# A change to a kernel

A Trainium2 kernel in raw Bass. Each change is traced through the code before it is run; then its result is given, and at the end why.

## The inputs

From the reference program:

~~~python
kernel_name = 'mk_xattn_seq_d1_seqx_r8_1af5b7'
_drawn_inputs = setup_inputs
def setup_inputs(seed: int=0):
    np.random.seed(seed)
    _w = jnp.asarray
    def _rec_inputs():
        import jax
        import jax.numpy as jnp
        _rk = jax.random.key(seed)
        x = -0.0002928 + 1 * jax.random.normal(jax.random.fold_in(_rk, 1), (16, 100, 128), jnp.float32)
        _lenS = 100 - jax.random.randint(jax.random.fold_in(_rk, 7), (16,), 0, max(1, 100 // 4) + 1, jnp.int32)
        _lenS2 = 1444 - jax.random.randint(jax.random.fold_in(_rk, 8), (16,), 0, max(1, 1444 // 4) + 1, jnp.int32)
        _ctx_1024P = jax.random.normal(jax.random.fold_in(_rk, 11), (16, 16, 128), jnp.float32)
        _ctx_1024c = jax.random.dirichlet(jax.random.fold_in(_rk, 511), 0.3 * jnp.ones((16,), jnp.float32), (16, 1444))
        _ctx_1024t = jnp.einsum('bsk,bkd->bsd', _ctx_1024c, _ctx_1024P)
        _ctx_1024t = _ctx_1024t * jax.lax.rsqrt(jnp.mean(jnp.square(_ctx_1024t)) + 1e-12) * 0.953939
        ctx_1024 = -1.39393e-06 + 0.999914 * (_ctx_1024t + 0.3 * jax.random.normal(jax.random.fold_in(_rk, 611), (16, 1444, 128), jnp.float32))
        return (x, ctx_1024)
    x, ctx_1024 = _rec_inputs()
    def _L0_xattn_setup():
        import jax, jax.numpy as jnp
        import numpy as np
        NUM_HEADS = 16
        NEG = jnp.float32(-2 ** 32 + 1)
        key = jax.random.key(seed)
        ks = jax.random.split(key, 6)
        B, S, D = (2, 256, 128)
        init = (2.0 / (D + D)) ** 0.5
        return {'queries': jax.random.normal(ks[0], (B, S, D), jnp.float32), 'keys': jax.random.normal(ks[1], (B, S, D), jnp.float32), 'values': jax.random.normal(ks[2], (B, S, D), jnp.float32), 'Wq': jax.random.normal(ks[3], (D, D), jnp.float32) * init, 'bq': jnp.zeros((D,), jnp.float32), 'Wk': jax.random.normal(ks[4], (D, D), jnp.float32) * init, 'bk': jnp.zeros((D,), jnp.float32), 'Wv': jax.random.normal(ks[5], (D, D), jnp.float32) * init, 'bv': jnp.zeros((D,), jnp.float32)}
    _L0_xattn_all = _L0_xattn_setup()
    _L0_xattn_in = {k: v for k, v in _L0_xattn_all.items() if k in ('Wq', 'bq', 'Wk', 'bk', 'Wv', 'bv')}
    del _L0_xattn_all
    return {'x': x, 'ctx_1024': ctx_1024, 'L0_xattn_Wq': _L0_xattn_in['Wq'], 'L0_xattn_bq': _L0_xattn_in['bq'], 'L0_xattn_Wk': _L0_xattn_in['Wk'], 'L0_xattn_bk': _L0_xattn_in['bk'], 'L0_xattn_Wv': _L0_xattn_in['Wv'], 'L0_xattn_bv': _L0_xattn_in['bv']}
def setup_inputs(seed=0):
    import zlib
    import numpy as np
    out = dict(_drawn_inputs(seed))
    spreads = {'L0_xattn_bq': (0.0, 0.8), 'L0_xattn_bk': (0.0, 2.0), 'L0_xattn_bv': (0.0, 0.1)}
    factors = {}
    for name, (base, spread) in spreads.items():
        noise = np.random.default_rng([zlib.crc32(name.encode()), seed]).standard_normal(out[name].shape)
        drawn = base * np.exp(spread * noise) if base else spread * noise
        out[name] = jnp.asarray(drawn.astype(out[name].dtype))
    for name, factor in factors.items():
        out[name] = (out[name] * factor).astype(out[name].dtype)
    return out
~~~

## The kernel

This version passes the check below. Parts that the changes do not touch are left out, as marked.

~~~python
from contextlib import ExitStack
import concourse.bass as bass
from concourse import mybir
F32 = mybir.dt.float32
F32R = mybir.dt.float32r
I32 = mybir.dt.int32
ALU = mybir.AluOpType
ACT = mybir.ActivationFunctionType
AX = mybir.AxisListType
P = 128
BANK = 512
SLOTS = 4
HEADS = 16
QUAD = 4
PAIR = 2
VCOLS = 32
TILE = 128
SCORE_SLOTS = 3
PROB_SLOTS = 8
LEAD = 2
BOUND_LIMIT = 60.0
DEN_FLOOR = 1e-30
WARM_UPS = 9
NEG = float(2 ** 32)
def attention(
    nc: bass.Bass,
# ... lines 27 to 36 left out
):
    B, SQ, D = x.shape
    SK = ctxT.shape[2]
    DH = D // HEADS
    SCALE = 1.0 / DH ** 0.5
    KT = -(-SK // P)
    SKP = KT * P
    QUADS = HEADS // QUAD
    PAIRS = HEADS // PAIR
    HALVES = 2
    HALF_PAIRS = PAIRS // HALVES
    HALF_QUADS = QUADS // HALVES
    UNITS = KT * HALVES
    TILES = P // TILE
    TILE_HEADS = QUAD // TILES
    TCOLS = TILE_HEADS * SQ
    QCOLS = QUAD * SQ
    PCOLS = PAIR * SQ
    VW = D + 1
    VGROUP = 3
    VGROUPS = KT // VGROUP
    KCHUNKS = SKP // BANK
    QB = 4
    QGROUPS = B // QB
    assert D == P and DH * QUAD == 32 and VGROUP * VW <= BANK and HALF_PAIRS * VCOLS == P
    assert UNITS % SCORE_SLOTS == 0 and UNITS % PROB_SLOTS == 0 and B % 2 == 0 and B % QB == 0
    assert LEAD * HALF_QUADS == VGROUPS
    assert QB * SQ <= BANK and 2 * QB * SQ <= SK and QGROUPS <= QUADS and QCOLS <= BANK and HALVES * PCOLS <= BANK
    KPIECES = 2
    Q_BANKS = (0, 5, 6, 7)
    K_BANKS = (1, 2, 3)
    V_BANKS = (0, 1, 2, 3)
    Q_SPREAD_BANK = 4
    K_SPREAD_BANKS = (4, 5, 6, 7)
    assert SLOTS * DH == 32 and TILES in (1, HALF_QUADS) and HALF_QUADS * QCOLS == HALF_PAIRS * PCOLS
    REPLICAS = SLOTS * QUADS
    Q_HIGH, Q_LOW, K_HIGH, K_LOW = range(4)
    ctx = ExitStack()
    with ctx:
        def sb(name, shape, dt=F32):
            return ctx.enter_context(nc.sbuf_tensor(name, shape, dt))
        def sem(name):
            return ctx.enter_context(nc.semaphore(name))
# ... lines 80 to 82 left out
        wk_mixed = sb("wk_mixed", [P, D])
# ... lines 84 to 91 left out
        keyT = sb("keyT", [P, 2, SKP])
        queryT = sb("queryT", [P, B * SQ])
        query_rep = sb("query_rep", [P, QUADS, B * SQ], F32R)
        query_bd = sb("query_bd", [P, 2, QUADS, TCOLS], F32R)
# ... lines 96 to 99 left out
        k_parts = sb("k_parts", [P, 2, QUADS, SKP], F32R)
# ... lines 101 to 105 left out
        probs = sb("probs", [P, PROB_SLOTS, HALF_QUADS, QCOLS])
# ... lines 107 to 131 left out
        psum = ctx.enter_context(nc.psum_tensor("psum", [P, SCORE_SLOTS * HALF_QUADS + 2, BANK], F32))
        scores_ps = psum[:, 0:SCORE_SLOTS * HALF_QUADS, :].rearrange("p (a b) c -> p a b c", b=HALF_QUADS)
        o_ps = psum[:, SCORE_SLOTS * HALF_QUADS, :]
        work_ps = psum[:, SCORE_SLOTS * HALF_QUADS + 1, :]
# ... lines 136 to 163 left out
        first_projected = sem("first_projected")
        first_evacuated = sem("first_evacuated")
        work_filled = sem("work_filled")
# ... lines 167 to 179 left out
        o_copied = sem("o_copied")
# ... lines 181 to 207 left out
        FIRST_WORKS = KCHUNKS + VGROUPS + KCHUNKS
        WORKS = VGROUPS + 1 + KCHUNKS
        def works_before(b):
            if isinstance(b, int) and b == 0:
                return 0
            skipped = KCHUNKS if isinstance(b, int) and b == B - 1 else 0
            return FIRST_WORKS + WORKS * (b - 1) - skipped
        def pairs_loop(eng, first, last, body):
            with nc.Fori(0, (last - first) // 2, engines=[eng.engine], hint_back_edge=True) as i:
                for k in range(2):
                    body(first + k + 2 * i, (first + k) % 2)
        def general_path(eng, body, after=lambda: None):
            eng.wait_ge(path_chosen, 1)
            passed = eng.value_load(bounded[0:1, 0:1], min_val=0, max_val=B)
            with eng.If(passed < B):
                with nc.Fori(0, B, engines=[eng.engine]) as b:
                    body(b)
                after()
        def row(ap, b):
            return ap[b] if isinstance(b, int) else ap[bass.ds(b, 1)].rearrange("a p n -> (a p) n")
        def x_rows(b):
            return x_sb[:, b, :] if isinstance(b, int) else x_sb[:, bass.ds(b, 1), :].rearrange("q a d -> q (a d)")
        block = ctx.enter_context(nc.Block())
        @block.sync
        def _(sp):
            def load_keys(b, parity):
                sp.dma_start(keyT[:, parity, 0:SK], row(ctxT, b)).then_inc(key_loaded[parity], 16)
            def replicate(parity, source, slots):
                for t in range(QUADS):
                    for s in slots:
                        sp.dma_start(k_parts[s:P:SLOTS, parity, t, 0:SK].bitcast(F32),
                                     source[t:P:QUADS, :].bitcast(F32)).then_inc(k_replicated, 16)
            def spread_keys(b, parity):
                sp.wait_ge(k_high_ready, b + 1)
                replicate(parity, k_high, (0, 2))
                sp.wait_ge(k_low_ready, b + 1)
                replicate(parity, k_low, (1, 3))
            def store(b):
                sp.wait_ge(out_ready, b + 1)
                sp.dma_start(row(out, b), x_rows(b)).then_inc(out_stored, 16)
            sp.dma_start(wk_sb[:], Wk).then_inc(wk_loaded, 16)
            for c in range(KCHUNKS):
                end = min((c + 1) * BANK, SK)
                sp.dma_start(keyT[:, 0, c * BANK:end], ctxT[0][:, c * BANK:end]
                             ).then_inc(first_keys_loaded[c], 16)
            sp.dma_start(wv_sb[:, 0:D], Wv).then_inc(wv_loaded, 16)
            sp.dma_start(bv_sb[:], bv.to_broadcast([P, D])).then_inc(wv_loaded, 16)
            load_keys(1, 1)
            sp.dma_start(x_sb[:], x.rearrange("b q d -> q b d")).then_inc(x_loaded, 16)
            for ready, count, source, slots in ((q_relued, 2 * QGROUPS, q_high, (0, 1)), (q_split, 3, q_low, (2, 3))):
                sp.wait_ge(ready, count)
                for t in range(QUADS):
                    for n in slots:
                        sp.dma_start(
                            query_rep[n:P:SLOTS, t, :].rearrange("p (g n) -> p g n", n=QB * SQ).bitcast(F32),
                            source[t:P:QUADS].bitcast(F32)).then_inc(q_replicated, 16)
            sp.wait_ge(first_evacuated, KCHUNKS + VGROUPS)
            load_keys(2, 0)
            sp.wait_ge(first_q_selected, 1)
            sp.wait_ge(q_replicated, 16 * REPLICAS)
            spread_keys(1, 1)
            sp.wait_ge(work_filled, KCHUNKS + VGROUPS)
            load_keys(3, 1)
            sp.wait_ge(scores_ready, UNITS)
            spread_keys(2, 0)
            def batch(b, parity, load=True, spread=True):
                if load:
                    sp.wait_ge(work_filled, works_before(b) + WORKS - 1)
                    load_keys(b + 3, 1 - parity)
                store(b - 1)
                if spread:
                    sp.wait_ge(scores_ready, UNITS * (b + 1))
                    spread_keys(b + 2, parity)
            pairs_loop(sp, 1, B - 3, batch)
            batch(B - 3, (B - 3) % 2, load=False)
            store(B - 3)
            store(B - 2)
            store(B - 1)
            sp.wait_ge(out_stored, 16 * B)
            def general(b):
                sp.dma_start(x_rows(b), row(x, b)).then_inc(g_loaded, 16)
                sp.dma_start(keyT[:, 0, 0:SK], row(ctxT, b)).then_inc(g_loaded, 16)
                sp.wait_ge(g_out_made, b + 1)
                sp.dma_start(row(out, b), g_out[:]).then_inc(g_stored, 16)
            general_path(sp, general, lambda: sp.wait_ge(g_stored, 16 * B))
        @block.gpsimd
        def _(pool):
# ... lines 295 to 310 left out
            pool.wait_ge(mask_step, 1 + QUAD)
            nc.gpsimd.memset(keyT[:, :, SK:SKP], 0.0).then_inc(pads_zeroed, 1)
            nc.gpsimd.memset(wv_sb[:, D:VW], 1.0).then_inc(pads_zeroed, 1)
            nc.gpsimd.memset(ident[:], 0.0).then_inc(ident_ready, 1)
# ... lines 315 to 318 left out
            nc.gpsimd.memset(values[:, 0, :, :, PAIR * DH + 1:], 0.0).then_inc(values_zeroed, 1)
            nc.gpsimd.memset(k_parts[:, :, :, SK:SKP].bitcast(F32), 0.0).then_inc(pads_zeroed, 1)
            pool.wait_ge(q_projected, QGROUPS)
            nc.gpsimd.memset(values[:, 1, :, :, PAIR * DH + 1:], 0.0).then_inc(values_zeroed, 1)
        @block.scalar
        def _(act):
# ... lines 325 to 333 left out
            def relu_queries(g):
                act.wait_ge(q_projected, g + 1)
                for target in (queryT[:, g * QB * SQ:(g + 1) * QB * SQ], q_high[:, g, :]):
                    nc.scalar.activation(target, psum[:, Q_BANKS[g], 0:QB * SQ], ACT.Relu, bias=bq_sb[:]
                                         ).then_inc(q_relued, 1)
# ... lines 339 to 356 left out
            def batch(b, parity):
                for u in range(UNITS):
                    act.wait_ge(scores_ready, UNITS * b + u + 1)
                    if not isinstance(b, int) or b > 0 or u >= PROB_SLOTS:
                        act.wait_ge(pv_done, UNITS * b + u + 1 - PROB_SLOTS)
                    nc.scalar.activation(probs[:, u % PROB_SLOTS], scores_ps[:, u % SCORE_SLOTS, :, 0:QCOLS],
                                         ACT.Exp, scale=SCALE).then_inc(probs_ready, 1)
# ... lines 364 to 366 left out
            def general(b):
                with nc.Fori(0, HEADS, engines=[act.engine]) as h:
                    n = b * HEADS + h
                    act.wait_ge(g_masked, 4 * n + 4)
                    nc.scalar.activation(g_scores[:, 0:SK], g_scores[:, 0:SK], ACT.Exp, bias=g_stat[:, 1:2],
                                         accum_out=g_stat[:, 2:3]).then_inc(g_exped, 1)
            general_path(act, general)
        @block.tensor
        def _(pe):
            def work(index):
                if not isinstance(index, int) or index > 0:
                    pe.wait_ge(work_free, index)
            def project_keys(bank, parity, c, part, parts):
                end = min((c + 1) * BANK, SK)
                step = BANK // parts
                at, to = c * BANK + part * step, min(c * BANK + (part + 1) * step, end)
                return nc.tensor.matmul(bank[:, at - c * BANK:to - c * BANK], wk_mixed[:], keyT[:, parity, at:to],
                                        start=True, stop=True)
            def project_values(bank, parity, g, n):
                kt = g * VGROUP + n
                return nc.tensor.matmul(bank[:, n * VW:(n + 1) * VW], keyT[:, parity, kt * P:(kt + 1) * P],
                                        wv_sb[:], start=True, stop=True)
            def transpose_outputs():
                for n in range(HALVES * PAIR):
                    mm = nc.tensor.transpose(work_ps[0:SQ, n * P:(n + 1) * P], o_sb[:, n * SQ:(n + 1) * SQ],
                                             ident[:])
                return mm
            def prepare(b, parity, k, piece, index):
                if k == 0 and piece == 0:
                    pe.wait_ge(key_loaded[parity], 8 * (b - parity) + 16 * parity)
                if piece == 0:
                    work(index)
                if k < KCHUNKS:
                    mm = project_keys(work_ps, parity, k, piece, KPIECES)
                else:
                    mm = project_values(work_ps, parity, k - KCHUNKS, piece)
                if piece == (KPIECES if k < KCHUNKS else VGROUP) - 1:
                    mm.then_inc(work_filled, 1)
            def scores(b, parity, u):
                kt, half = divmod(u, HALVES)
                if isinstance(b, int) and b == 0:
                    if u == 0:
                        pe.wait_ge(first_k_spread, QUADS)
                        pe.wait_ge(first_q_spread, TILE_HEADS)
                    elif u == LEAD:
                        pe.wait_ge(first_k_spread, KCHUNKS * QUADS)
                elif u == 0:
                    pe.wait_ge(k_replicated, 16 * REPLICAS * b)
                    pe.wait_ge(qbd_ready, b)
                if not isinstance(b, int) or b > 0 or u >= SCORE_SLOTS:
                    pe.wait_ge(probs_ready, UNITS * b + u + 1 - SCORE_SLOTS)
                for n in range(HALF_QUADS):
                    t = half * HALF_QUADS + n
                    mm = nc.tensor.matmul(scores_ps[:, u % SCORE_SLOTS, n, 0:QCOLS],
                                          k_parts[:, parity, t, kt * P:(kt + 1) * P],
                                          query_bd[:, parity, t, :], start=True, stop=True)
                mm.then_inc(scores_ready, 1)
            def value_products(b, parity, u):
                kt, half = divmod(u, HALVES)
                if u == 0:
                    pe.wait_ge(v_ready, (KT + 1) * (b + 1))
                    if not isinstance(b, int) or b > 0:
                        pe.wait_ge(o_copied, b)
                pe.wait_ge(probs_ready, UNITS * b + u + 1)
                for c in range(HALF_PAIRS):
                    n, off = divmod(c * PCOLS, QCOLS)
                    mm = nc.tensor.matmul(
                        o_ps[c * VCOLS:(c + 1) * VCOLS, half * PCOLS:(half + 1) * PCOLS],
                        values[:, parity, kt, half * HALF_PAIRS + c, :],
                        probs[:, u % PROB_SLOTS, n, off:off + PCOLS],
                        start=(u == 0), stop=(kt == KT - 1), skip_group_check=True)
                mm.then_inc(pv_done, 1)
            OUTPUTS, NEXT, AFTER = (-1, 0, 0), 1, 2
            K, V = 0, KCHUNKS
            def key_pieces(k, ahead):
                return tuple((k, piece, ahead) for piece in range(KPIECES))
            def value_pieces(k):
                return tuple(((k, piece, NEXT),) for piece in range(VGROUP))
            FIRST_SIDE_WORK = (
                ((), key_pieces(K, NEXT), (), key_pieces(K + 1, NEXT), (), key_pieces(K + 2, NEXT), ()),
                ((), *value_pieces(V), (), (), ()),
                ((), *value_pieces(V + 1), (), *value_pieces(V + 2)[:2]),
                (value_pieces(V + 2)[2], (), *value_pieces(V + 3), key_pieces(K, AFTER),
                 key_pieces(K + 1, AFTER) + key_pieces(K + 2, AFTER)),
            )
            SIDE_WORK = (
                ((), *value_pieces(V), (), (OUTPUTS,), ()),
                ((), *value_pieces(V + 1), (), (), key_pieces(K, AFTER)),
                ((), *value_pieces(V + 2), (), (), key_pieces(K + 1, AFTER)),
                ((), *value_pieces(V + 3), (), (), key_pieces(K + 2, AFTER)),
            )
            GROUP = UNITS // len(SIDE_WORK)
            assert GROUP * len(SIDE_WORK) == UNITS and GROUP <= PROB_SLOTS and GROUP + 1 == len(SIDE_WORK[0])
            def batch(b, parity, first=False, last=False, keys=True):
                used = works_before(b)
                side = FIRST_SIDE_WORK if first else SIDE_WORK
                def side_work(steps):
                    nonlocal used
                    for step in steps:
                        k, piece, ahead = step
                        if step == OUTPUTS:
                            work(used)
                            pe.wait_ge(o_copied, b)
                            transpose_outputs().then_inc(work_filled, 1)
                            used = used + 1
                        elif not last and (keys or ahead == NEXT):
                            prepare(b + ahead, (parity + ahead) % 2, k, piece, used)
                            if piece == (KPIECES if k < KCHUNKS else VGROUP) - 1:
                                used = used + 1
                size = GROUP // 2 if last else GROUP
                for start in range(0, UNITS, size):
                    for u in range(start, start + size):
                        group, n = divmod(u, GROUP)
                        if n == 0:
                            side_work(side[group][0])
                        if u + LEAD < UNITS:
                            scores(b, parity, u + LEAD)
                        elif not last:
                            scores(b + 1, 1 - parity, u + LEAD - UNITS)
                        side_work(side[group][1 + n])
                    if last and start == UNITS // 2:
                        check_batches(used)
                    if last and start == UNITS // 2 + size:
                        count_batches()
                    for u in range(start, start + size):
                        value_products(b, parity, u)
                return used
            def check_batches(used):
                pe.wait_ge(selectors_ready, 1)
                work(used)
                pe.wait_ge(bound_made, B)
                nc.tensor.matmul(work_ps[0:B, 0:HEADS], bound_terms[:], head_sum[:], start=True, stop=True)
                pe.wait_ge(kept_counted, B)
                nc.tensor.matmul(work_ps[0:B, HEADS:HEADS + 1], kept_keys[:], ones[:, 0:1],
                                 start=True, stop=True).then_inc(checks_summed, 1)
            def count_batches():
                pe.wait_ge(check_step, 4)
                nc.tensor.matmul(work_ps[0:1, 0:1], batch_checks[:, 3:4], ones[0:B, 0:1],
                                 start=True, stop=True).then_inc(checks_summed, 1)
            def project_queries(g):
                nc.tensor.matmul(psum[:, Q_BANKS[g], 0:QB * SQ], wq_mixed[:], xT_sb[:, g * QB * SQ:(g + 1) * QB * SQ],
                                 start=True, stop=True).then_inc(q_projected, 1)
            def first_scores(u):
                pe.wait_ge(first_evacuated, KCHUNKS + (u + 1) * HALF_QUADS)
                scores(0, 0, u)
            def select(bank, t, high, low, high_kind, low_kind):
                nc.tensor.matmul(bank, selectors[:, t, high_kind], high, start=True, stop=False)
                return nc.tensor.matmul(bank, selectors[:, t, low_kind], low, start=False, stop=True)
            pe.wait_ge(ones_ready, 1)
            for _ in range(WARM_UPS):
                nc.tensor.matmul(psum[:, Q_SPREAD_BANK, 0:P], ones[:], ones[:], start=True, stop=True)
            pe.wait_ge(wq_permuted, 1)
            pe.wait_ge(first_xT_loaded, 16)
            project_queries(0)
            pe.wait_ge(wk_permuted, 1)
            for c in range(KCHUNKS):
                pe.wait_ge(first_keys_loaded[c], 16)
                project_keys(psum[:, K_BANKS[c], :], 0, c, 0, 1).then_inc(first_projected, 1)
            pe.wait_ge(selecting, 5 + QUADS)
            pe.wait_ge(q_split, 1)
            for t in range(QUADS):
                mm = select(psum[:, Q_SPREAD_BANK, t * SQ:(t + 1) * SQ], t, q_high[:, 0, 0:SQ], q_low[:, 0, 0:SQ],
                            Q_HIGH, Q_LOW)
            mm.then_inc(first_q_selected, 1)
            pe.wait_ge(xT_loaded, 16)
            for g in range(1, QGROUPS):
# ... lines 533 to 536 left out
            for g in range(VGROUPS):
                if g > 0:
                    pe.wait_ge(first_evacuated, g)
                for n in range(VGROUP):
                    mm = project_values(psum[:, V_BANKS[g], :], 0, g, n)
                mm.then_inc(first_projected, 1)
            for c in range(KCHUNKS):
                end = min((c + 1) * BANK, SK)
# ... lines 545 to 548 left out
                for t in range(QUADS):
# ... lines 550 to 555 left out
                    select(psum[:, K_SPREAD_BANKS[t], 0:end - c * BANK], t, k_high[:, c * BANK:end],
                           k_low[:, c * BANK:end], K_HIGH, K_LOW).then_inc(first_k_selected, 1)
                if c == KCHUNKS - 2:
                    first_scores(0)
# ... lines 560 to 568 left out
            pe.wait_ge(path_chosen, 1)
            pe.wait_ge(o_copied, B)
            transpose_outputs().then_inc(work_filled, 1)
            def general(b):
                pe.wait_ge(g_loaded, 32 * (b + 1))
                for c in range(KCHUNKS):
                    nc.tensor.matmul(psum[:, c, :], wk_mixed[:], keyT[:, 0, c * BANK:(c + 1) * BANK],
                                     start=True, stop=True)
                    nc.tensor.matmul(psum[:, KCHUNKS + c, :], ones[:], keyT[:, 0, c * BANK:(c + 1) * BANK],
                                     start=True, stop=True).then_inc(g_projected, 1)
                pe.wait_ge(g_keys_made, 3 * (b + 1))
                for kt in range(KT):
                    c, n = divmod(kt, BANK // P)
                    nc.tensor.matmul(psum[:, c, n * P:(n + 1) * P], keyT[:, 0, kt * P:(kt + 1) * P],
                                     wv_sb[:, 0:D], start=True, stop=True).then_inc(g_values_projected, 1)
                with nc.Fori(0, HEADS, engines=[pe.engine]) as h:
                    n = b * HEADS + h
                    pe.wait_ge(g_prepared, 2 * (b + 1))
                    pe.wait_ge(g_query_made, n + 1)
                    for c in range(KCHUNKS):
                        mm = nc.tensor.matmul(psum[0:SQ, c, :], g_query, g_keys[:, c * BANK:(c + 1) * BANK],
                                              start=True, stop=True)
                    mm.then_inc(g_scored, 1)
                    pe.wait_ge(g_exped, n + 1)
                    for kt in range(KT):
                        c, m = divmod(kt, BANK // P)
                        mm = nc.tensor.transpose(psum[:, KCHUNKS + c, m * P:m * P + SQ],
                                                 g_scores[:, kt * P:(kt + 1) * P], ident[0:SQ, 0:SQ])
                    mm.then_inc(g_transposed, 1)
                    pe.wait_ge(g_copied, n + 1)
                    for kt in range(KT):
                        mm = nc.tensor.matmul(work_ps[0:SQ, 0:DH], g_probsT[:, kt, 0:SQ],
                                              g_values[:, kt, bass.ds(h * DH, DH)],
                                              start=(kt == 0), stop=(kt == KT - 1))
                    mm.then_inc(g_summed, 1)
            general_path(pe, general)
        @block.vector
        def _(dve):
            v = nc.vector
            def read_keys(b, c, index, before=True):
                end = min((c + 1) * BANK, SK)
                filled, free, bank = (work_filled, work_free, work_ps) if before else \
                    (first_projected, first_evacuated, psum[:, K_BANKS[c], :])
                if c == 0 and before:
                    dve.wait_ge(k_high_ready, b)
                    dve.wait_ge(k_cent_ready, b)
                dve.wait_ge(filled, index + 1)
                v.tensor_scalar(k_raw[:, c * BANK:end], bank[:, 0:end - c * BANK], bk_sb[:], None,
                                ALU.add, ALU.max, accum_out=k_chunk_max[:, c:c + 1]).then_inc(free, 1)
            def max_keys(b, parity, used, before=True):
                dve.wait_ge(work_free if before else first_evacuated, used)
                v.tensor_reduce(k_max[:, parity:parity + 1], k_chunk_max[:], AX.X, ALU.max).then_inc(k_max_ready, 1)
                dve.wait_ge(k_max_ready, 2 * b + 1)
                v.tensor_scalar(k_max[:, parity:parity + 1], k_max[:, parity:parity + 1], 0.0, None, ALU.max
                                ).then_inc(k_max_ready, 1)
                dve.wait_ge(k_max_ready, 2 * b + 2)
            def center_keys(target, parity, done):
                v.tensor_scalar(target[:, 0:SK], k_raw[:, 0:SK], 0.0, k_max[:, parity:parity + 1], ALU.max, ALU.subtract
                                ).then_inc(done, 1)
            def low_keys(done, at=slice(0, SK)):
                v.tensor_tensor(k_low[:, at], k_cent[:, at], k_high[:, at].bitcast(F32), ALU.subtract
                                ).then_inc(done, 1)
            def bound_scores(b, parity):
                at = slice(b, b + 1) if isinstance(b, int) else bass.ds(b, 1)
                v.tensor_tensor(bound_terms[:, at], k_max[:, parity:parity + 1], q_max[:, at], ALU.mult
                                ).then_inc(bound_made, 1)
            def finish_values(b, parity, g, index, before=True):
                rows = slice(g * VGROUP, (g + 1) * VGROUP)
                filled, free, bank = (work_filled, work_free, work_ps) if before else \
                    (first_projected, first_evacuated, psum[:, V_BANKS[g], :])
                dve.wait_ge(filled, index + 1)
                work = bank[:, 0:VGROUP * VW].rearrange("p (n w) -> p n w", w=VW)
                v.tensor_scalar(keep[:, rows], work[:, :, D], 0.0, None, ALU.not_equal).then_inc(keep_ready, 1)
                v.tensor_tensor(v_biased[:, g % 2], work[:, :, 0:D],
                                bv_sb[:].unsqueeze(1).to_broadcast([P, VGROUP, D]), ALU.add
                                ).then_inc(free, 1)
                dve.wait_ge(keep_ready, VGROUPS * b + g + 1)
                dve.wait_ge(free, index + 1)
                for n in range(VGROUP):
                    kt = g * VGROUP + n
                    v.tensor_scalar(values[:, parity, kt, :, 0:PAIR * DH],
                                    v_biased[:, g % 2, n].rearrange("p (a w) -> p a w", w=PAIR * DH),
                                    0.0, keep[:, kt:kt + 1], ALU.max, ALU.mult).then_inc(v_ready, 1)
            def finish_keep(b, parity):
                v.tensor_copy(values[:, parity, :, :, PAIR * DH],
                              keep[:].unsqueeze(2).to_broadcast([P, KT, PAIRS])).then_inc(v_ready, 1)
                at = slice(b, b + 1) if isinstance(b, int) else bass.ds(b, 1)
                v.tensor_reduce(kept_keys[:, at], keep[:], AX.X, ALU.add).then_inc(kept_counted, 1)
            def spread_queries(b, parity):
                src = query_rep[:, :, b * SQ:(b + 1) * SQ] if isinstance(b, int) else \
                    query_rep[:, :, bass.ds(b * SQ, SQ)]
                for t in range(QUADS):
                    ins = v.tensor_tensor(
                        query_bd[:, parity, t, :].rearrange("p (h q) -> p h q", h=TILE_HEADS),
                        src[:, t].bitcast(F32).unsqueeze(1).to_broadcast([P, TILE_HEADS, SQ]),
                        blockmask[:].unsqueeze(2).to_broadcast([P, TILE_HEADS, SQ]), ALU.mult)
                ins.then_inc(qbd_ready, 1)
            def copy_outputs(b):
                dve.wait_ge(pv_done, UNITS * (b + 1))
                v.tensor_copy(o_sb[:], o_ps[:, 0:HALVES * PCOLS]).then_inc(o_copied, 1)
            def finish_outputs(b, index):
                dve.wait_ge(work_filled, index + 1)
                t = work_ps[0:SQ, :].rearrange("q (rj c w) -> q rj c w", c=HALF_PAIRS, w=VCOLS)
                v.tensor_scalar(inv_den[:], t[:, :, :, PAIR * DH], DEN_FLOOR, None, ALU.max).then_inc(den_read, 1)
                dve.wait_ge(den_read, b + 1)
                v.reciprocal(inv_den[:], inv_den[:]).then_inc(den_inverted, 1)
                dve.wait_ge(den_inverted, b + 1)
                o = o_norm[:].rearrange("q (r c j d) -> q r c j d", r=HALVES, c=HALF_PAIRS, j=PAIR)
                t = work_ps[0:SQ, :].rearrange("q (r j c w) -> q r j c w", r=HALVES, j=PAIR, w=VCOLS)
                i = inv_den[:].rearrange("q (r j) c -> q r j c", j=PAIR)
                for j, done in ((0, o_half_normed), (1, work_free)):
                    v.tensor_tensor(o[:, :, :, j, :], t[:, :, j, :, j * DH:(j + 1) * DH],
                                    i[:, :, j, :].unsqueeze(3).to_broadcast([SQ, HALVES, HALF_PAIRS, DH]),
                                    ALU.mult).then_inc(done, 1)
                dve.wait_ge(o_half_normed, b + 1)
                dve.wait_ge(work_free, index + 1)
                at = slice(b, b + 1) if isinstance(b, int) else bass.ds(b, 1)
                v.scalar_tensor_tensor(out=x_rows(b), in0=o_norm[:], scalar=q_mask[:, at], in1=x_rows(b),
                                       op0=ALU.mult, op1=ALU.add).then_inc(out_ready, 1)
            def split_keys(b, parity, used):
                max_keys(b, parity, used)
                if isinstance(b, int) and b == 1:
                    dve.wait_ge(first_k_selected, KCHUNKS * QUADS)
                else:
                    dve.wait_ge(k_replicated, 16 * REPLICAS * (b - 1))
                center_keys(k_high, parity, k_high_ready)
                center_keys(k_cent, parity, k_cent_ready)
                dve.wait_ge(k_high_ready, b + 1)
                dve.wait_ge(k_cent_ready, b + 1)
                low_keys(k_low_ready)
            def first_batch():
                for c in range(KCHUNKS):
                    read_keys(1, c, c)
                split_keys(1, 1, KCHUNKS)
                dve.wait_ge(values_zeroed, 2)
                used = KCHUNKS
                finish_values(1, 1, 0, used)
                dve.wait_ge(mask_step, 1 + QUAD)
                dve.wait_ge(q_replicated, 16 * REPLICAS)
                spread_queries(1, 1)
                for g in range(1, VGROUPS):
# ... lines 710 to 719 left out
            def batch(b, parity, last=False, keys=True):
                used = works_before(b)
                copy_outputs(b - 1)
                if last:
                    finish_outputs(b - 1, used)
                    return used + 1
                finish_values(b + 1, 1 - parity, 0, used)
                finish_outputs(b - 1, used + 1)
                used = used + 2
                for g in range(1, VGROUPS):
                    finish_values(b + 1, 1 - parity, g, used)
                    used = used + 1
                    if g == VGROUPS - 1:
                        finish_keep(b + 1, 1 - parity)
                        spread_queries(b + 1, 1 - parity)
                        bound_scores(b + 1, 1 - parity)
                    if keys:
                        read_keys(b + 2, g - 1, used)
                        used = used + 1
                if keys:
                    split_keys(b + 2, parity, used)
            def mask_queries():
                dve.wait_ge(x_loaded, 16)
                v.tensor_reduce(q_sum[:], x_sb[:], AX.X, ALU.add).then_inc(q_masked, 1)
                dve.wait_ge(q_masked, 2)
                v.tensor_scalar(q_mask[:], q_sum[:], 0.0, None, ALU.not_equal).then_inc(q_masked, 1)
                dve.wait_ge(q_masked, 3)
            def max_queries():
                v.tensor_reduce(q_max[:], queryT[:].rearrange("p (b q) -> p b q", b=B), AX.X, ALU.max
                                ).then_inc(q_masked, 1)
                dve.wait_ge(q_masked, 1)
            def low_queries(groups, at):
                relued = queryT[:].rearrange("p (g n) -> p g n", n=QB * SQ)
                v.tensor_tensor(q_low[:, groups, at], relued[:, groups, at], q_high[:, groups, at].bitcast(F32),
                                ALU.subtract).then_inc(q_split, 1)
            def mix_columns(target, source, done):
                v.tensor_copy(target[:].rearrange("d (i t) -> d i t", t=QUADS),
                              source[:].rearrange("d (t i) -> d i t", t=QUADS)).then_inc(done, 1)
# ... lines 758 to 791 left out
            dve.wait_ge(checks_summed, 1)
            v.tensor_reduce(batch_checks[:, 0:1], work_ps[0:B, 0:HEADS], AX.X, ALU.max).then_inc(check_step, 1)
            v.tensor_scalar(batch_checks[:, 2:3], work_ps[0:B, HEADS:HEADS + 1], 0.5, None, ALU.is_ge
                            ).then_inc(check_step, 1)
# ... lines 796 to 801 left out
            dve.wait_ge(checks_summed, 2)
            v.tensor_copy(bounded[:], work_ps[0:1, 0:1]).then_inc(path_chosen, 1)
            copy_outputs(B - 1)
            finish_outputs(B - 1, used)
            def flat(ap, parts=P):
                return ap.rearrange("p (c n) -> p c n", n=BANK)
            def general(b):
# ... lines 809 to 859 left out
def kernel(**inputs):
# ... lines 861 to 876 left out
    args = [nc.dram_tensor(f"in_{name}", value.shape, mybir.dt.from_np(value.dtype), kind="ExternalInput").ap()
            for name, value in arrays.items()]
    args.append(nc.dram_tensor("out", a["x"].shape, F32, kind="ExternalOutput").ap())
# ... lines 880 to 883 left out
~~~

## The check

Each version is built for the chip and then run in the instruction-level simulator with its race detector on. The run must end, and the outputs must be finite and agree with the reference within bounds. A version can fail by a data race, a semaphore race, a deadlock, NaN or inf, wrong values, a read of memory that it has not written, or a refusal by the build. The simulator fills memory that was never written with NaN and refuses most reads of bytes that still belong to an earlier tile.

## Change 1, to the kernel above

~~~diff
--- before.py
+++ after.py
@@ -14,10 +14,10 @@
 QUAD = 4
 PAIR = 2
 VCOLS = 32
-TILE = 128
+TILE = 64
 SCORE_SLOTS = 3
-PROB_SLOTS = 8
-LEAD = 2
+PROB_SLOTS = 6
+LEAD = 3
 BOUND_LIMIT = 60.0
 DEN_FLOOR = 1e-30
 WARM_UPS = 9
@@ -60,9 +60,11 @@
     QGROUPS = B // QB
     assert D == P and DH * QUAD == 32 and VGROUP * VW <= BANK and HALF_PAIRS * VCOLS == P
     assert UNITS % SCORE_SLOTS == 0 and UNITS % PROB_SLOTS == 0 and B % 2 == 0 and B % QB == 0
-    assert LEAD * HALF_QUADS == VGROUPS
+    assert LEAD == SCORE_SLOTS and UNITS % LEAD == 0
     assert QB * SQ <= BANK and 2 * QB * SQ <= SK and QGROUPS <= QUADS and QCOLS <= BANK and HALVES * PCOLS <= BANK
-    KPIECES = 2
+    EARLY_UNITS = VGROUPS // HALF_QUADS
+    CYCLE = LEAD
+    CYCLES = UNITS // CYCLE
     Q_BANKS = (0, 5, 6, 7)
     K_BANKS = (1, 2, 3)
     V_BANKS = (0, 1, 2, 3)
@@ -272,12 +274,12 @@
             spread_keys(2, 0)
             def batch(b, parity, load=True, spread=True):
                 if load:
-                    sp.wait_ge(work_filled, works_before(b) + WORKS - 1)
+                    sp.wait_ge(work_filled, works_before(b) + VGROUPS)
                     load_keys(b + 3, 1 - parity)
-                store(b - 1)
                 if spread:
                     sp.wait_ge(scores_ready, UNITS * (b + 1))
                     spread_keys(b + 2, parity)
+                store(b - 1)
             pairs_loop(sp, 1, B - 3, batch)
             batch(B - 3, (B - 3) % 2, load=False)
             store(B - 3)
@@ -376,11 +378,9 @@
             def work(index):
                 if not isinstance(index, int) or index > 0:
                     pe.wait_ge(work_free, index)
-            def project_keys(bank, parity, c, part, parts):
+            def project_keys(bank, parity, c):
                 end = min((c + 1) * BANK, SK)
-                step = BANK // parts
-                at, to = c * BANK + part * step, min(c * BANK + (part + 1) * step, end)
-                return nc.tensor.matmul(bank[:, at - c * BANK:to - c * BANK], wk_mixed[:], keyT[:, parity, at:to],
+                return nc.tensor.matmul(bank[:, 0:end - c * BANK], wk_mixed[:], keyT[:, parity, c * BANK:end],
                                         start=True, stop=True)
             def project_values(bank, parity, g, n):
                 kt = g * VGROUP + n
@@ -391,24 +391,23 @@
                     mm = nc.tensor.transpose(work_ps[0:SQ, n * P:(n + 1) * P], o_sb[:, n * SQ:(n + 1) * SQ],
                                              ident[:])
                 return mm
-            def prepare(b, parity, k, piece, index):
-                if k == 0 and piece == 0:
+            def prepare(b, parity, k, index):
+                if k == 0:
                     pe.wait_ge(key_loaded[parity], 8 * (b - parity) + 16 * parity)
-                if piece == 0:
-                    work(index)
+                work(index)
                 if k < KCHUNKS:
-                    mm = project_keys(work_ps, parity, k, piece, KPIECES)
+                    mm = project_keys(work_ps, parity, k)
                 else:
-                    mm = project_values(work_ps, parity, k - KCHUNKS, piece)
-                if piece == (KPIECES if k < KCHUNKS else VGROUP) - 1:
-                    mm.then_inc(work_filled, 1)
+                    for n in range(VGROUP):
+                        mm = project_values(work_ps, parity, k - KCHUNKS, n)
+                mm.then_inc(work_filled, 1)
             def scores(b, parity, u):
                 kt, half = divmod(u, HALVES)
                 if isinstance(b, int) and b == 0:
                     if u == 0:
                         pe.wait_ge(first_k_spread, QUADS)
                         pe.wait_ge(first_q_spread, TILE_HEADS)
-                    elif u == LEAD:
+                    elif u == EARLY_UNITS:
                         pe.wait_ge(first_k_spread, KCHUNKS * QUADS)
                 elif u == 0:
                     pe.wait_ge(k_replicated, 16 * REPLICAS * b)
@@ -417,9 +416,11 @@
                     pe.wait_ge(probs_ready, UNITS * b + u + 1 - SCORE_SLOTS)
                 for n in range(HALF_QUADS):
                     t = half * HALF_QUADS + n
-                    mm = nc.tensor.matmul(scores_ps[:, u % SCORE_SLOTS, n, 0:QCOLS],
-                                          k_parts[:, parity, t, kt * P:(kt + 1) * P],
-                                          query_bd[:, parity, t, :], start=True, stop=True)
+                    for j in range(TILES):
+                        rows = slice(j * TILE, (j + 1) * TILE)
+                        mm = nc.tensor.matmul(scores_ps[:, u % SCORE_SLOTS, j, n * TCOLS:(n + 1) * TCOLS],
+                                              k_parts[rows, parity, t, kt * P:(kt + 1) * P],
+                                              query_bd[rows, parity, t, :], start=True, stop=True)
                 mm.then_inc(scores_ready, 1)
             def value_products(b, parity, u):
                 kt, half = divmod(u, HALVES)
@@ -429,66 +430,53 @@
                         pe.wait_ge(o_copied, b)
                 pe.wait_ge(probs_ready, UNITS * b + u + 1)
                 for c in range(HALF_PAIRS):
-                    n, off = divmod(c * PCOLS, QCOLS)
+                    n, tile = divmod(c, TILES)
                     mm = nc.tensor.matmul(
                         o_ps[c * VCOLS:(c + 1) * VCOLS, half * PCOLS:(half + 1) * PCOLS],
                         values[:, parity, kt, half * HALF_PAIRS + c, :],
-                        probs[:, u % PROB_SLOTS, n, off:off + PCOLS],
+                        probs[:, u % PROB_SLOTS, tile, n * PCOLS:(n + 1) * PCOLS],
                         start=(u == 0), stop=(kt == KT - 1), skip_group_check=True)
                 mm.then_inc(pv_done, 1)
-            OUTPUTS, NEXT, AFTER = (-1, 0, 0), 1, 2
-            K, V = 0, KCHUNKS
-            def key_pieces(k, ahead):
-                return tuple((k, piece, ahead) for piece in range(KPIECES))
-            def value_pieces(k):
-                return tuple(((k, piece, NEXT),) for piece in range(VGROUP))
-            FIRST_SIDE_WORK = (
-                ((), key_pieces(K, NEXT), (), key_pieces(K + 1, NEXT), (), key_pieces(K + 2, NEXT), ()),
-                ((), *value_pieces(V), (), (), ()),
-                ((), *value_pieces(V + 1), (), *value_pieces(V + 2)[:2]),
-                (value_pieces(V + 2)[2], (), *value_pieces(V + 3), key_pieces(K, AFTER),
-                 key_pieces(K + 1, AFTER) + key_pieces(K + 2, AFTER)),
-            )
-            SIDE_WORK = (
-                ((), *value_pieces(V), (), (OUTPUTS,), ()),
-                ((), *value_pieces(V + 1), (), (), key_pieces(K, AFTER)),
-                ((), *value_pieces(V + 2), (), (), key_pieces(K + 1, AFTER)),
-                ((), *value_pieces(V + 3), (), (), key_pieces(K + 2, AFTER)),
-            )
-            GROUP = UNITS // len(SIDE_WORK)
-            assert GROUP * len(SIDE_WORK) == UNITS and GROUP <= PROB_SLOTS and GROUP + 1 == len(SIDE_WORK[0])
+            NEXT, AFTER = 1, 2
+            OUTPUTS = (-1, 0)
+            KEYS = tuple((c, AFTER) for c in range(KCHUNKS))
+            VALUES = tuple((KCHUNKS + g, NEXT) for g in range(VGROUPS))
+            SIDE_WORK = tuple((step,) for step in VALUES + KEYS + (OUTPUTS,))
+            FIRST_SIDE_WORK = (((0, NEXT), (1, NEXT)), ((2, NEXT),), *((step,) for step in VALUES), KEYS[0:2], KEYS[2:])
+            LAST_SIDE_WORK = ((), (OUTPUTS,)) + ((),) * (CYCLES - 2)
+            assert CYCLES == len(SIDE_WORK) == len(FIRST_SIDE_WORK) == len(LAST_SIDE_WORK)
             def batch(b, parity, first=False, last=False, keys=True):
                 used = works_before(b)
-                side = FIRST_SIDE_WORK if first else SIDE_WORK
-                def side_work(steps):
+                side = FIRST_SIDE_WORK if first else LAST_SIDE_WORK if last else SIDE_WORK
+                def next_scores(u):
+                    if u < UNITS:
+                        scores(b, parity, u)
+                    elif not last:
+                        scores(b + 1, 1 - parity, u - UNITS)
+                def side_work(step):
                     nonlocal used
-                    for step in steps:
-                        k, piece, ahead = step
-                        if step == OUTPUTS:
-                            work(used)
-                            pe.wait_ge(o_copied, b)
-                            transpose_outputs().then_inc(work_filled, 1)
-                            used = used + 1
-                        elif not last and (keys or ahead == NEXT):
-                            prepare(b + ahead, (parity + ahead) % 2, k, piece, used)
-                            if piece == (KPIECES if k < KCHUNKS else VGROUP) - 1:
-                                used = used + 1
-                size = GROUP // 2 if last else GROUP
-                for start in range(0, UNITS, size):
-                    for u in range(start, start + size):
-                        group, n = divmod(u, GROUP)
-                        if n == 0:
-                            side_work(side[group][0])
-                        if u + LEAD < UNITS:
-                            scores(b, parity, u + LEAD)
-                        elif not last:
-                            scores(b + 1, 1 - parity, u + LEAD - UNITS)
-                        side_work(side[group][1 + n])
-                    if last and start == UNITS // 2:
+                    k, ahead = step
+                    if step == OUTPUTS:
+                        work(used)
+                        pe.wait_ge(o_copied, b)
+                        transpose_outputs().then_inc(work_filled, 1)
+                        used = used + 1
+                    elif keys or ahead == NEXT:
+                        prepare(b + ahead, (parity + ahead) % 2, k, used)
+                        used = used + 1
+                for cycle in range(CYCLES):
+                    units = range(cycle * CYCLE, (cycle + 1) * CYCLE)
+                    for step in side[cycle][:-1]:
+                        side_work(step)
+                    for u in units:
+                        next_scores(u + LEAD)
+                    for step in side[cycle][-1:]:
+                        side_work(step)
+                    if last and cycle == CYCLES // 2:
                         check_batches(used)
-                    if last and start == UNITS // 2 + size:
+                    if last and cycle == CYCLES // 2 + 1:
                         count_batches()
-                    for u in range(start, start + size):
+                    for u in units:
                         value_products(b, parity, u)
                 return used
             def check_batches(used):
@@ -507,7 +495,8 @@
                 nc.tensor.matmul(psum[:, Q_BANKS[g], 0:QB * SQ], wq_mixed[:], xT_sb[:, g * QB * SQ:(g + 1) * QB * SQ],
                                  start=True, stop=True).then_inc(q_projected, 1)
             def first_scores(u):
-                pe.wait_ge(first_evacuated, KCHUNKS + (u + 1) * HALF_QUADS)
+                if u < EARLY_UNITS:
+                    pe.wait_ge(first_evacuated, KCHUNKS + (u + 1) * HALF_QUADS)
                 scores(0, 0, u)
             def select(bank, t, high, low, high_kind, low_kind):
                 nc.tensor.matmul(bank, selectors[:, t, high_kind], high, start=True, stop=False)
@@ -521,7 +510,7 @@
             pe.wait_ge(wk_permuted, 1)
             for c in range(KCHUNKS):
                 pe.wait_ge(first_keys_loaded[c], 16)
-                project_keys(psum[:, K_BANKS[c], :], 0, c, 0, 1).then_inc(first_projected, 1)
+                project_keys(psum[:, K_BANKS[c], :], 0, c).then_inc(first_projected, 1)
             pe.wait_ge(selecting, 5 + QUADS)
             pe.wait_ge(q_split, 1)
             for t in range(QUADS):
@@ -693,6 +682,7 @@
                     dve.wait_ge(k_replicated, 16 * REPLICAS * (b - 1))
                 center_keys(k_high, parity, k_high_ready)
                 center_keys(k_cent, parity, k_cent_ready)
+            def finish_keys(b):
                 dve.wait_ge(k_high_ready, b + 1)
                 dve.wait_ge(k_cent_ready, b + 1)
                 low_keys(k_low_ready)
@@ -700,6 +690,7 @@
                 for c in range(KCHUNKS):
                     read_keys(1, c, c)
                 split_keys(1, 1, KCHUNKS)
+                finish_keys(1)
                 dve.wait_ge(values_zeroed, 2)
                 used = KCHUNKS
                 finish_values(1, 1, 0, used)
@@ -723,21 +714,20 @@
                 if last:
                     finish_outputs(b - 1, used)
                     return used + 1
-                finish_values(b + 1, 1 - parity, 0, used)
-                finish_outputs(b - 1, used + 1)
-                used = used + 2
-                for g in range(1, VGROUPS):
-                    finish_values(b + 1, 1 - parity, g, used)
-                    used = used + 1
-                    if g == VGROUPS - 1:
-                        finish_keep(b + 1, 1 - parity)
+                finish_keys(b + 1)
+                for g in range(VGROUPS):
+                    finish_values(b + 1, 1 - parity, g, used + g)
+                    if g == 0:
                         spread_queries(b + 1, 1 - parity)
-                        bound_scores(b + 1, 1 - parity)
-                    if keys:
-                        read_keys(b + 2, g - 1, used)
-                        used = used + 1
+                finish_keep(b + 1, 1 - parity)
+                bound_scores(b + 1, 1 - parity)
+                used = used + VGROUPS
                 if keys:
+                    for c in range(KCHUNKS):
+                        read_keys(b + 2, c, used + c)
+                    used = used + KCHUNKS
                     split_keys(b + 2, parity, used)
+                finish_outputs(b - 1, used)
             def mask_queries():
                 dve.wait_ge(x_loaded, 16)
                 v.tensor_reduce(q_sum[:], x_sb[:], AX.X, ALU.add).then_inc(q_masked, 1)
~~~

### Trace

1. Hunks in diff order.
- Constants: `TILE` 128→64, `PROB_SLOTS` 8→6, `LEAD` 2→3.
- Asserts: `EARLY_UNITS`, `CYCLE` and `CYCLES` replace `KPIECES`.
- `sync` batch: lower `work_filled` threshold before `load_keys`; `store` moves after `spread_keys`.
- `project_keys`/`prepare`: one matmul per key chunk, one call per value group.
- `scores`: row tiles j, bank j, columns n*TCOLS.
- `value_products`: new `probs` index.
- Side work tables and `batch` of the tensor engine are rewritten; `first_scores` waits only for early units.
- Vector: `low_keys` goes into `finish_keys`, called one batch later; values, keys and outputs are regrouped; `spread_queries` is earlier.

2. Numbers. KT=12, UNITS=24, HALF_QUADS=2, VGROUPS=4, KCHUNKS=3. Now TILES=2, TILE_HEADS=2, TCOLS=200, QCOLS=400, PCOLS=200, EARLY_UNITS=2, CYCLES=8. The asserts hold: 24%3=0, 24%6=0, LEAD==3, TILES==HALF_QUADS, 800==800. Side tables: 4+3+1=8; 2+4+2=8; 2+6=8.

3. Does a 64-row tile hold the right heads? `k_parts[s:P:SLOTS]` takes `source[t:P:QUADS]`, and mixed columns are `(i t)`, so partition 4i+s holds dim i of quad t, and a head owns 32 partitions. Tile j holds heads 2j and 2j+1 of the quad. Scores land at bank j, column n*200+h*100+q. Pair c of a half is quad c//2, pair c%2; `n, tile = divmod(c, TILES)` reads `probs[.., tile, n*200:(n+1)*200]`. The Exp covers both banks at 0:400, all written. The layout agrees. `blockmask` must be 1 where (p//32)%2==h; its construction is left out, as are the increments of `first_q_spread`, but the printed uses are in terms of TILE_HEADS.

4. Do two row tiles meet in one PSUM bank? The Trainium skill's PSUM page says unordered TensorE writes from different row tiles of one tiling mode to one bank × quadrant collide. Here rows 0–63 always go to j=0 and rows 64–127 to j=1, separate banks. n=0 and n=1 share a bank from the same row tile, disjoint columns, each a complete start/stop matmul, so cleared bits cost nothing. Operands start at partitions 0 and 64, which are legal. `scores_ready` sits on the final matmul; the TensorE page states matmuls complete in program order, so one increment covers all four.

5. Can slots deadlock or be overwritten? Cycle c issues scores 3c+3..3c+5, the last waiting `probs_ready` for exp 3c+2. That exp waits pv_done 3c+3-6=3c-3; PE has issued 3c products. First trip: scores 3 needs exp 0, which has no pv wait. Middle c=4: scores 17 needs exp 14, pv 9, with 12 issued. Last c=7 moves to batch b+1 with the same linear counts. Exp u writes slot u%6 only after product u-6. This cannot lock.

6. First batch banks. Score slot 2 is banks 4,5, which are K_SPREAD_BANKS. Is slot 2 written too early now that LEAD=3? `elif u == EARLY_UNITS:` waits `first_k_spread` for KCHUNKS*QUADS before unit 2, and units 0,1 (banks 0–3) wait `first_evacuated`. The first side step `(0, NEXT)` now precedes `next_scores` and writes bank 7, also a spread bank. It is covered if `first_scores` already issued unit 2; the calls after `first_scores(0)` are left out. The new `if u < EARLY_UNITS` only makes sense if units through LEAD-1 are called.

7. Work indices. PE batch b: values used..+3, keys +4..+6, outputs +7. Vector: `finish_values(.., used + g)`, `read_keys(.., used + c)` after +4, `finish_outputs(b - 1, used)` at +7. WORKS=8 matches. With keys=False both put outputs at +4, and `works_before(15)` subtracts 3. Batch 0: keys 0–2, values 3–6, keys 7–9, FIRST_WORKS=10, the same sequence as before, so the hidden part of `first_batch` keeps its indices. Last: outputs at used in cycle 1, then `work(used)` for the checks; Vector returns used+1.

8. `load_keys(b+3, 1-parity)` overwrites keys b+1. Their projections ended in batch b-1, and their value projections are works used..used+3 of batch b; `works_before(b) + VGROUPS` waits for exactly those. Keys b+2 sit in the other parity. Ordered.

9. Delayed `low_keys`. `split_keys(b+2)` in batch b writes k_high and k_cent; `finish_keys(b+2)` opens batch b+1 after `copy_outputs(b)`. Each key index gets one: 1 in `first_batch`, 2..15 in batches 1..14. Is k_low overwritten while replicated? `split_keys(b+1)` waited `k_replicated` 256*b, so the k_low of b has been read. Are k_high/k_cent overwritten before `low_keys` read them? `split_keys(b+2)` waits k_replicated 256*(b+1), which includes low replicas following `k_low_ready`. `read_keys` still waits k_high_ready and k_cent_ready before k_raw is rewritten.

10. Does that delay make a cycle? Scores of b+1 come in cycle 7 of PE batch b and need replicas b+1. Those need `finish_keys(b+1)` at the start of Vector batch b, needing pv_done 24*b, PE batch b-1 finished. PE batch b-1 needs replicas b, one step earlier, and keys b+1, loaded in `sync` batch b-2 before its spread. PE batch b needs keys b+2, whose load is issued in `sync` batch b-1 ahead of the blocking spread. First trip: load 2, spread 1, load 3, then `spread_keys(2, 0)` blocks until Vector batch 1 starts after pv_done 24; PE batch 0 needs only replica 1 by then. The chain always steps back.

11. Outputs. OUTPUTS in cycle 7 waits `o_copied` ≥ b, made at the start of Vector batch b. `finish_outputs(b-1)` closes Vector batch b, so transposes have read `o_sb` before `copy_outputs(b)` writes it. PE batch b+1 product 0 waits `o_copied` b+1. `store(b-1)` after the spread waits out_ready b, given at the end of Vector batch b, already passed when k_low b+2 appears. Tail stores 12 to 15 remain.

12. `spread_queries(b+1)` after g==0 writes query_bd[1-parity], last read by batch b-1 scores, finished by pv_done 24*b; PE waits qbd_ready b+1. The values buffer has the same guard. `bound_scores` reads k_max[1-parity], while `split_keys` writes the other column. v_ready still totals 13 per batch.

13. Key matmuls are 512, 512 and 420 columns, one bank each. `general` is partly left out; views that depended on PROB_SLOTS cannot be excluded.

14. Weighing: no fault found in the printed lines. The riskiest new access is unit 2's early write of banks 4,5, closed by `elif u == EARLY_UNITS:` with its `first_k_spread` wait. What remains is the unseen mask code and general-path views. The forecast is a pass.

Verdict before the run: it passes the check (chance of passing: 83 in 100).

### Result

The version passed the check. It also gave the right result on a Trainium2 chip.

## Why change 1 passed

A near version failed with a data race:

~~~text
RaceCondition: Single-core race (core 0)
READ(keyT) without proper synchronization with prior op WRITE(keyT) that updates odd_keys_loaded to 16, but this READ only waited on odd_keys_loaded >= 0. The prior op is SDMA packets on HWDGE queue of SP (qSPDynamicHW) engines 0,1,2,3,4,5,6,7,8,9,10,11,12,13,14,15 (#6 on engine 0).
Prior Instruction I-58 :  SP DMACopy out=[dt.float32@keyT_set+1536:[[3072, 128], [1, 1444]]] in=[dt.float32@in_ctxT_set+184832:[[1444, 128], [1, 1444]]] queue=qSPDynamicHW mode=Copy oob_is_err=True cce_op=AluOpType.bypass single_packet=False ant_dge_precooked=True  update:S[odd_keys_loaded]+=16
[cut]
~~~

From that version to this one:

~~~diff
--- before.py
+++ after.py
@@ -467,9 +467,9 @@
                 for cycle in range(CYCLES):
                     units = range(cycle * CYCLE, (cycle + 1) * CYCLE)
-                    for step in side[cycle][1:]:
+                    for step in side[cycle][:-1]:
                         side_work(step)
                     for u in units:
                         next_scores(u + LEAD)
-                    for step in side[cycle][0:1]:
+                    for step in side[cycle][-1:]:
                         side_work(step)
                     if last and cycle == CYCLES // 2:
~~~

The weak point is the order inside a two-step side entry. `prepare` waits for loaded keys only under `if k == 0:`, and that one wait must cover chunks 1 and 2 as well as the value groups. Chunk 0 must therefore be issued first on the tensor engine.

`FIRST_SIDE_WORK` opens with `((0, NEXT), (1, NEXT))`. The passing loops, `side[cycle][:-1]` before the scores and `side[cycle][-1:]` after them, run chunk 0 and then chunk 1. For b=1, parity=1 the wait is 8*0+16=16.

The near version ran `side[cycle][1:]` first, so `(1, NEXT)` read `keyT` before that wait. The message fits: the write is at `keyT_set+1536` (parity 1, as SKP is 1536) from `in_ctxT_set+184832`, which is 128*1444, batch 1. That is `load_keys(1, 1)`. The read had "only waited on odd_keys_loaded >= 0". The message does not print the reading instruction; it is likely chunk 1's matmul.

One-step entries behave alike in both versions; only the first entry and `KEYS[0:2]` change order. The swap would also have given `read_keys(1, 0, 0)` chunk 1's result (not run).

The deciding rule comes from the message and the code. The Trainium skill's DMA page agrees that a reader needs the full completion count.

The trace in hindsight. The forecast was right, but the trace never tested the risk that the near version shows. Step 6 places `(0, NEXT)` before `next_scores`, and step 7 lists batch 0 as "keys 0–2, values 3–6, keys 7–9", which is the true order. Neither quotes `if k == 0:` or the `key_loaded` wait, which makes that order necessary.



Steps 4, 5 and 7 to 12 recount correctly and close the row tiles, slots, work indices and delayed `low_keys`. Steps 3, 6 and 13 rested on left-out lines: the mask, the remaining `first_scores` calls and the general path. The pass settles the first two for this run; whether the general path ran is not printed.

To carry over. When a change reorders a list of steps of which only the first carries the wait (here `if k == 0:`), expand the slices for every entry length and check that the waiting step is issued first.
